# Two staging slots for the projected queries in phase A, with a store semaphore for each slot

A Trainium2 kernel in raw Bass, reviewed for correctness before it was run.

## The reference

~~~python
import numpy as np
import jax
import jax.numpy as jnp
def _softmax(x, axis=-1):
    return jax.nn.softmax(x, axis=axis)
def _gelu(x):
    return jax.nn.gelu(x, approximate=True)
def _silu(x):
    return jax.nn.silu(x)
def _sigmoid(x):
    return jax.nn.sigmoid(x)
def _layernorm(x, axis=-1, eps=1e-05):
    m = jnp.mean(x, axis=axis, keepdims=True)
    v = jnp.var(x, axis=axis, keepdims=True)
    return (x - m) / jnp.sqrt(v + eps)
def _scatter_add(tgt, idx, src, axis=0):
    return tgt.at[idx].add(src)
def _segment_sum(src, seg, n):
    return jax.ops.segment_sum(src, seg, n)
kernel_name = 'mk_perceiver_d1_seqx_r2_20d557'
def setup_inputs(seed: int=0):
    np.random.seed(seed)
    _w = jnp.asarray
    def _rec_inputs():
        import jax
        import jax.numpy as jnp
        _rk = jax.random.key(seed)
        x = -0.0002928 + 1 * jax.random.normal(jax.random.fold_in(_rk, 1), (128, 32, 512), jnp.float32)
        _lenS = 32 - jax.random.randint(jax.random.fold_in(_rk, 7), (128,), 0, max(1, 32 // 4) + 1, jnp.int32)
        _lenS2 = 257 - jax.random.randint(jax.random.fold_in(_rk, 8), (128,), 0, max(1, 257 // 4) + 1, jnp.int32)
        _ctx_1024P = jax.random.normal(jax.random.fold_in(_rk, 11), (128, 16, 512), jnp.float32)
        _ctx_1024c = jax.random.dirichlet(jax.random.fold_in(_rk, 511), 0.3 * jnp.ones((16,), jnp.float32), (128, 257))
        _ctx_1024t = jnp.einsum('bsk,bkd->bsd', _ctx_1024c, _ctx_1024P)
        _ctx_1024t = _ctx_1024t * jax.lax.rsqrt(jnp.mean(jnp.square(_ctx_1024t)) + 1e-12) * 0.953939
        ctx_1024 = -1.39393e-06 + 0.999914 * (_ctx_1024t + 0.3 * jax.random.normal(jax.random.fold_in(_rk, 611), (128, 257, 512), jnp.float32))
        _validS = jnp.arange(32)[None, :] < _lenS[:, None]
        _validS2 = jnp.arange(257)[None, :] < _lenS2[:, None]
        _causal = jnp.tril(jnp.ones((32, 32), dtype=bool))
        mask_BxSxS2_ik0 = jnp.where(jnp.broadcast_to(_validS2[:, None, :], (128, 32, 257)), 0, 1).astype(jnp.int32)
        return (x, ctx_1024, mask_BxSxS2_ik0)
    x, ctx_1024, mask_BxSxS2_ik0 = _rec_inputs()
    def _L0_xattn_setup():
        import jax, jax.numpy as jnp
        import numpy as np
        import math
        B, S, D, H = (2, 1024, 512, 16)
        DK = D // H
        def _split_heads(x):
            b, s, _ = x.shape
            return x.reshape(b, s, H, DK).transpose(0, 2, 1, 3)
        key = jax.random.key(seed)
        ks = jax.random.split(key, 12)
        s = 1.0 / math.sqrt(D)
        inp = {'query': jax.random.normal(ks[0], (B, S, D), jnp.float32), 'key': jax.random.normal(ks[1], (B, S, D), jnp.float32), 'value': jax.random.normal(ks[2], (B, S, D), jnp.float32), 'mask': jnp.tril(jnp.ones((S, S), jnp.int32))[None].repeat(B, axis=0), 'Wq': jax.random.normal(ks[3], (D, D), jnp.float32) * s, 'bq': jnp.zeros((D,), jnp.float32), 'Wk': jax.random.normal(ks[4], (D, D), jnp.float32) * s, 'bk': jnp.zeros((D,), jnp.float32), 'Wv': jax.random.normal(ks[5], (D, D), jnp.float32) * s, 'bv': jnp.zeros((D,), jnp.float32), 'Wo': jax.random.normal(ks[6], (D, D), jnp.float32) * s, 'bo': jnp.zeros((D,), jnp.float32)}
        return inp
    _L0_xattn_all = _L0_xattn_setup()
    _L0_xattn_in = {k: v for k, v in _L0_xattn_all.items() if k in ('Wq', 'bq', 'Wk', 'bk', 'Wv', 'bv', 'Wo', 'bo')}
    del _L0_xattn_all
    def _L0_attn_setup():
        import jax, jax.numpy as jnp
        import numpy as np
        B, T, D, H = (1, 2048, 512, 16)
        DK = D // H
        SCALE = 1.0 / float(np.sqrt(DK))
        NEG = -1000000000.0
        key = jax.random.key(seed)
        k1, k2, k3 = jax.random.split(key, 3)
        x = jax.random.normal(k1, (B, T, D), dtype=jnp.float32)
        Wqkv = jax.random.normal(k2, (3 * D, D), dtype=jnp.float32) * 0.02
        Wout = jax.random.normal(k3, (D, D), dtype=jnp.float32) * 0.02
        return {'x': x, 'Wqkv': Wqkv, 'Wout': Wout}
    _L0_attn_all = _L0_attn_setup()
    _L0_attn_in = {k: v for k, v in _L0_attn_all.items() if k in ('Wqkv', 'Wout')}
    del _L0_attn_all
    def _L0_ffn_setup():
        import jax, jax.numpy as jnp
        import numpy as np
        NUM_OPS, B, T, D = (8, 8, 256, 512)
        key = jax.random.key(seed)
        k1, k2, k3, k4 = jax.random.split(key, 4)
        x = jax.random.normal(k1, (B, T, D), dtype=jnp.float32)
        W = jax.random.normal(k2, (NUM_OPS, D, D), dtype=jnp.float32) * 0.02
        b = jnp.zeros((NUM_OPS, D), dtype=jnp.float32)
        logits = 0.001 * jax.random.normal(k3, (NUM_OPS,), dtype=jnp.float32)
        u = jax.random.uniform(k4, (NUM_OPS,), dtype=jnp.float32, minval=1e-06, maxval=1.0 - 1e-06)
        return {'x': x, 'W': W, 'b': b, 'logits': logits, 'u': u}
    _L0_ffn_all = _L0_ffn_setup()
    _L0_ffn_in = {k: v for k, v in _L0_ffn_all.items() if k in ('W', 'b', 'logits', 'u')}
    del _L0_ffn_all
    return {'x': x, 'ctx_1024': ctx_1024, 'mask_BxSxS2_ik0': mask_BxSxS2_ik0, 'L0_xattn_Wq': _L0_xattn_in['Wq'], 'L0_xattn_bq': _L0_xattn_in['bq'], 'L0_xattn_Wk': _L0_xattn_in['Wk'], 'L0_xattn_bk': _L0_xattn_in['bk'], 'L0_xattn_Wv': _L0_xattn_in['Wv'], 'L0_xattn_bv': _L0_xattn_in['bv'], 'L0_xattn_Wo': _L0_xattn_in['Wo'], 'L0_xattn_bo': _L0_xattn_in['bo'], 'L0_attn_Wqkv': _L0_attn_in['Wqkv'], 'L0_attn_Wout': _L0_attn_in['Wout'], 'L0_ffn_W': _L0_ffn_in['W'], 'L0_ffn_b': _L0_ffn_in['b'], 'L0_ffn_logits': _L0_ffn_in['logits'], 'L0_ffn_u': _L0_ffn_in['u']}
def reference(x, ctx_1024, mask_BxSxS2_ik0, L0_xattn_Wq, L0_xattn_bq, L0_xattn_Wk, L0_xattn_bk, L0_xattn_Wv, L0_xattn_bv, L0_xattn_Wo, L0_xattn_bo, L0_attn_Wqkv, L0_attn_Wout, L0_ffn_W, L0_ffn_b, L0_ffn_logits, L0_ffn_u):
    import jax
    import jax.numpy as jnp
    def _L0_xattn_ref(query, key, value, mask, Wq, bq, Wk, bk, Wv, bv, Wo, bo):
        import jax, jax.numpy as jnp
        import numpy as np
        import math
        B, S, D, H = (2, 1024, 512, 16)
        DK = D // H
        def _split_heads(x):
            b, s, _ = x.shape
            return x.reshape(b, s, H, DK).transpose(0, 2, 1, 3)
        q = _split_heads(query @ Wq + bq)
        k = _split_heads(key @ Wk + bk)
        v = _split_heads(value @ Wv + bv)
        scores = jnp.einsum('bhqd,bhkd->bhqk', q, k) / math.sqrt(DK)
        scores = jnp.where(mask[:, None, :, :] == 0, jnp.float32(-1000000000.0), scores)
        p = jax.nn.softmax(scores, axis=-1)
        x = jnp.einsum('bhqk,bhkd->bhqd', p, v)
        x = x.transpose(0, 2, 1, 3).reshape(query.shape[0], -1, D)
        return x @ Wo + bo
    def _L0_attn_ref(x, Wqkv, Wout):
        import jax, jax.numpy as jnp
        import numpy as np
        B, T, D, H = (1, 2048, 512, 16)
        DK = D // H
        SCALE = 1.0 / float(np.sqrt(DK))
        NEG = -1000000000.0
        b, t, d = x.shape
        qkv = jnp.einsum('btd,ed->bte', x, Wqkv)
        qkv = qkv.reshape(b, t, 3, H, DK).transpose(2, 0, 3, 1, 4)
        q, k, v = (qkv[0], qkv[1], qkv[2])
        scores = jnp.einsum('bhtd,bhsd->bhts', q, k) * SCALE
        scores = jnp.clip(scores, -10.0, 10.0)
        mask = jnp.triu(jnp.full((t, t), NEG, dtype=scores.dtype), k=1)
        scores = scores + mask[None, None, :, :]
        attn = jax.nn.softmax(scores, axis=-1)
        out = jnp.einsum('bhts,bhsd->bhtd', attn, v)
        out = out.transpose(0, 2, 1, 3).reshape(b, t, d)
        return jnp.einsum('btd,ed->bte', out, Wout)
    def _L0_ffn_ref(x, W, b, logits, u):
        import jax, jax.numpy as jnp
        import numpy as np
        NUM_OPS, B, T, D = (8, 8, 256, 512)
        gumbel = -jnp.log(-jnp.log(u))
        idx = jnp.argmax(jax.nn.log_softmax(logits) + gumbel)
        out = jnp.einsum('btd,de->bte', x, W[idx]) + b[idx]
        return out
    x = x + _L0_xattn_ref(_layernorm(x, axis=-1), ctx_1024, ctx_1024, mask_BxSxS2_ik0, L0_xattn_Wq, L0_xattn_bq, L0_xattn_Wk, L0_xattn_bk, L0_xattn_Wv, L0_xattn_bv, L0_xattn_Wo, L0_xattn_bo)
    x = x + _L0_attn_ref(_layernorm(x, axis=-1), L0_attn_Wqkv, L0_attn_Wout)
    x = x + _L0_ffn_ref(_layernorm(x, axis=-1), L0_ffn_W, L0_ffn_b, L0_ffn_logits, L0_ffn_u)
    return x
_drawn_inputs = setup_inputs
def setup_inputs(seed=0):
    import zlib
    import numpy as np
    out = dict(_drawn_inputs(seed))
    spreads = {'L0_xattn_bq': (0.0, 0.343),
     'L0_xattn_bk': (0.0, 0.8),
     'L0_xattn_bv': (0.0, 0.1),
     'L0_xattn_bo': (0.0, 0.1),
     'L0_ffn_b': (0.0, 0.1)}
    factors = {}
    for name, (base, spread) in spreads.items():
        noise = np.random.default_rng([zlib.crc32(name.encode()), seed]).standard_normal(out[name].shape)
        drawn = base * np.exp(spread * noise) if base else spread * noise
        out[name] = jnp.asarray(drawn.astype(out[name].dtype))
    for name, factor in factors.items():
        out[name] = (out[name] * factor).astype(out[name].dtype)
    return out
~~~

## The kernel before

This version passed the check below.

Parts that the change does not touch are left out, as marked.

~~~python
import math
from contextlib import ExitStack
import concourse.bass as bass
from concourse import mybir
F32 = mybir.dt.float32
F32R = mybir.dt.float32r
I32 = mybir.dt.int32
U32 = mybir.dt.uint32
ALU = mybir.AluOpType
ACT = mybir.ActivationFunctionType
AX = mybir.AxisListType
P = 128
B, S, D, H = 128, 32, 512, 16
DK = D // H
KEYS = 257
NK = KEYS - 1
C = D // P
HG = P // DK
TOK = B * S
SUP = 512
NSUP = TOK // SUP
TILES = SUP // P
PAIRS = B // 2
QUADS = B // 4
OPS = 8
SCALE = float(DK) ** -0.5
EPS = 1e-5
MASKED = -1e30
FAR = 3.0e38
def wait(eng, sem, value):
    if not (isinstance(value, int) and value <= 0):
        eng.wait_ge(sem, value)
def product3(eng, out, w_hi, w_lo, m_hi, m_lo):
    last = None
    for c in range(C):
        for k, (w, m) in enumerate(((w_hi, m_hi), (w_hi, m_lo), (w_lo, m_hi))):
            last = eng.matmul(out, w(c), m(c), start=(c == 0 and k == 0), stop=(c == C - 1 and k == 2))
    return last
def inverse_deviation(dve, x, w, step_sem, base):
    stats, mv, small = w["stats"], w["mv"], w["small"]
# ... lines 41 to 49 left out
    dve.wait_ge(step_sem, base + 2)
    dve.tensor_scalar(v, mv[:, :, 1], EPS, None, ALU.add).then_inc(step_sem, 1)
    dve.wait_ge(step_sem, base + 3)
    dve.tensor_scalar(y.bitcast(I32), v.bitcast(I32), -0.5, MAGIC, ALU.mult, ALU.add).then_inc(step_sem, 1)
# ... lines 54 to 69 left out
MAGIC = 1597463007.0
NEWTON = 3
LN_STEPS = 4 + 3 * NEWTON
def split_context(dve, w, p, par, h):
    raw = w["ctx"][:, par, h]
    keys = slice(h * NK, (h + 1) * NK)
    for c in range(C):
        i = dve.tensor_scalar(w["split_hi"][:, par, c, keys], raw[:, c, 0:NK], raw[:, c, NK:KEYS],
                              None, ALU.subtract)
    i.then_inc(w["cx_hi_done"], 1)
    dve.wait_ge(w["cx_hi_done"], p * 2 + (h + 1))
# ... lines 81 to 91 left out
def self_weight_low(dve, w, n):
    dve.wait_ge(w["w_hi_done"], n + 1)
    dve.tensor_tensor(w["c_lo"][n].rearrange("p c n -> p (c n)"), w["staging"][n].rearrange("p c n -> p (c n)"),
                      w["c_hi"][n].bitcast(F32).rearrange("p c n -> p (c n)"),
                      ALU.subtract).then_inc(w["w_lo_done"], 1)
def phase_a(nc, io, w, scr):
    with ExitStack() as ctx:
        def sb(name, shape, dt=F32):
            return ctx.enter_context(nc.sbuf_tensor("a_" + name, shape, dt))
        def sem(name):
            return ctx.enter_context(nc.semaphore("a_" + name))
        raw = sb("raw", [P, 4, C, D])
        wq_hi = sb("wq_hi", [P, C, D], F32R)
        wq_lo = sb("wq_lo", [P, C, D], F32R)
        last_t = sb("last_t", [P, C, B])
        bq = sb("bq", [P, C])
        bqs = sb("bqs", [P, C])
        bv = sb("bv", [P, C])
        x = sb("x", [P, 2, TILES, D])
        xt_hi, xt_lo = w["split_hi"], w["split_lo"]
        q = w["v"][:, 1].rearrange("p (a b) n -> p a (b n)", a=1).rearrange("p a (b g t) -> p (a b) g t", g=C, t=64)
        pick = sb("pick", [1, 8, OPS])
        best = sb("best", [1, OPS])
        ps = ctx.enter_context(nc.psum_tensor("a_ps", [P, 8, 512], F32))
        PROJ, TRN, VL = (0, 1), (2, 3), 4
        weights_in = [sem(f"weights_in{k}") for k in range(4)]
        consts_in, last_in, pick_in = sem("consts_in"), sem("last_in"), sem("pick_in")
        pick_act, pick_dve = sem("pick_act"), sem("pick_dve")
        x_in = [sem("x_in0"), sem("x_in1")]
        hi_done, lo_done = sem("hi_done"), sem("lo_done")
        bqs_done = sem("bqs_done")
        vl_mm, vl_done = sem("vl_mm"), sem("vl_done")
        step_sem, xn_done = sem("ln_step"), sem("xn_done")
        transposed = sem("transposed")
        xt_hi_done, xt_lo_done = sem("xt_hi_done"), sem("xt_lo_done")
        q_mm, q_evac = sem("q_mm"), sem("q_evac")
        q_stored = w["q_stored"]
        block = ctx.enter_context(nc.Block())
        hi = (wq_hi, w["wk_hi"], w["wv_hi"], w["wo_hi"])
        lo = (wq_lo, w["wk_lo"], w["wv_lo"], w["wo_lo"])
        @block.sync
        def _(sp):
            def load(s, par):
                wait(sp, transposed, 4 * (s - 1))
                sp.dma_start(x[:, par], io["x"][s].rearrange("t p n -> p t n")).then_inc(x_in[par], 16)
            def store(s):
                sp.wait_ge(q_evac, s * 4 + 4)
                sp.dma_start(scr["q"][s].rearrange("a p n -> p a n"),
                             q.rearrange("p a g t -> p a (g t)")).then_inc(q_stored, 16)
            load(0, 0)
            sp.dma_start(pick[:, 0, :], io["logits"]).then_inc(pick_in, 16)
            sp.dma_start(pick[:, 1, :], io["u"]).then_inc(pick_in, 16)
            names = ("Wq", "Wk", "Wv", "Wo")
            sp.dma_start(raw[:, 0], io["Wq"]).then_inc(weights_in[0], 16)
            sp.dma_start(bq[:], io["bq"]).then_inc(consts_in, 16)
            sp.dma_start(bv[:], io["bv"]).then_inc(consts_in, 16)
            sp.dma_start(w["bk"][:], io["bk"]).then_inc(consts_in, 16)
            load(1, 1)
            for k in (2, 1, 3):
                sp.dma_start(raw[:, k], io[names[k]]).then_inc(weights_in[k], 16)
            sp.dma_start(last_t[:], io["ctx_last"]).then_inc(last_in, 16)
            load(2, 0)
            load(3, 1)
            store(0)
            load(4, 0)
            store(1)
            with sp.Fori(1, NSUP // 2 - 2) as i:
                load(i * 2 + 3, 1)
                store(i * 2)
                load(i * 2 + 4, 0)
                store(i * 2 + 1)
            load(NSUP - 1, 1)
            store(NSUP - 4)
            load_context(sp, io, w, 0, 0)
            store(NSUP - 3)
            load_context(sp, io, w, 1, 1)
            store(NSUP - 2)
            store(NSUP - 1)
            sp.wait_ge(q_stored, 16 * (NSUP - 1))
        CHUNKS_AFTER = ((0, 1), (2, 3), (), ())
        def steps(eng, step, before_last):
            step(0, 0)
            step(1, 1)
            with eng.Fori(1, NSUP // 2 - 1) as i:
                step(i * 2, 0)
                step(i * 2 + 1, 1)
            step(NSUP - 2, 0, norm=False)
            before_last()
            step(NSUP - 1, 1, norm=False, turn=False)
        @block.scalar
        def _(act):
            def high(s, par, c):
                act.wait_ge(transposed, s * 4 + (c + 1))
                if c == 0:
                    wait(act, q_mm, (s - 1) * 4)
                act.copy(xt_hi[:, par, c, :], ps[:, TRN[c % 2], :]).then_inc(xt_hi_done, 1)
            def weight(k):
                act.wait_ge(weights_in[k], 16)
                act.copy(hi[k][:], raw[:, k]).then_inc(hi_done, 1)
            def step(s, par, norm=True, turn=True):
                if isinstance(s, int) and s < 2:
                    weight((2, 1)[s])
                for g in range(C):
                    act.wait_ge(q_mm, s * 4 + (g + 1))
                    if g == 0:
                        wait(act, q_stored, s * 16)
                    act.activation(q[:, :, g, :], ps[:, PROJ[g % 2], :].rearrange("p (a t) -> p a t", t=64),
                                   ACT.Identity, bias=bqs[:, g:g + 1], scale=SCALE).then_inc(q_evac, 1)
                    if turn:
                        for c in CHUNKS_AFTER[g]:
                            high(s + 1, 1 - par, c)
            def select():
                act.wait_ge(pick_in, 32)
                act.activation(pick[:, 6, :], pick[:, 1, :], ACT.Ln).then_inc(pick_act, 1)
                act.wait_ge(pick_act, 1)
                act.activation(pick[:, 1, :], pick[:, 6, :], ACT.Ln, scale=-1.0).then_inc(pick_act, 1)
                act.wait_ge(pick_dve, 2)
                act.activation(pick[:, 4, :], pick[:, 0, :], ACT.Exp, bias=pick[:, 3, 0:1],
                               accum_out=pick[:, 5, 0:1]).then_inc(pick_act, 1)
                act.wait_ge(pick_act, 3)
                act.activation(pick[:, 6, 0:1], pick[:, 5, 0:1], ACT.Ln).then_inc(pick_act, 1)
            select()
            weight(0)
            for c in range(C):
                high(0, 0, c)
            act.wait_ge(bqs_done, 1)
            steps(act, step, lambda: weight(3))
        @block.vector
        def _(dve):
            def ln_start(s, par, nth):
                dve.wait_ge(x_in[par], nth * 16)
                inverse_deviation(dve, x[:, par], w, step_sem, s * LN_STEPS)
            def ln_end(s, par):
                normalise(dve, x[:, par], x[:, par], w, xn_done, step_sem, s * LN_STEPS)
            def lows(s, par, chunks=range(C)):
                for c in chunks:
                    dve.wait_ge(xt_hi_done, s * 4 + (c + 1))
                    dve.tensor_tensor(xt_lo[:, par, c, :], ps[:, TRN[c % 2], :], xt_hi[:, par, c, :].bitcast(F32),
                                      ALU.subtract).then_inc(xt_lo_done, 1)
            def step(s, par, norm=True):
                if norm:
                    ln_start(s + 2, par, s // 2 + 2 if isinstance(s, int) else nth[0])
                lows(s + 1, 1 - par, (0, 1))
                if norm:
                    ln_end(s + 2, par)
                lows(s + 1, 1 - par, (2, 3))
            def last_values():
                dve.wait_ge(vl_mm, 1)
                for g in range(C):
                    i = dve.tensor_scalar(w["v_last"][:, :, g], ps[:, VL, g * B:(g + 1) * B], bv[:, g:g + 1],
                                          None, ALU.add)
                i.then_inc(vl_done, 1)
            def largest_logit():
                dve.wait_ge(pick_in, 32)
                dve.tensor_reduce(pick[:, 2, 0:1], pick[:, 0, :], AX.X, ALU.max).then_inc(pick_dve, 1)
                dve.wait_ge(pick_dve, 1)
                dve.tensor_scalar(pick[:, 3, 0:1], pick[:, 2, 0:1], -1.0, None, ALU.mult).then_inc(pick_dve, 1)
            def select():
                dve.wait_ge(pick_act, 4)
# ... lines 251 to 257 left out
                dve.max_index(w["choice"][:], best[:], pick[:, 4, :]).then_inc(pick_dve, 1)
            nth = [None]
            largest_logit()
            ln_start(0, 0, 1)
            ln_end(0, 0)
            select()
            dve.wait_ge(consts_in, 48)
            dve.tensor_scalar(bqs[:], bq[:], SCALE, None, ALU.mult).then_inc(bqs_done, 1)
            lows(0, 0)
            ln_start(1, 1, 1)
# ... lines 268 to 274 left out
            step(NSUP - 2, 0, norm=False)
            last_values()
            dve.wait_ge(q_mm, (NSUP - 1) * 4)
            dve.wait_ge(w["ctx_in"][0], 32)
# ... lines 279 to 281 left out
        def _(pe):
# ... lines 283 to 290 left out
            def step(s, par, norm=True, turn=True):
                pe.wait_ge(xt_lo_done, s * 4 + 4)
                for g in range(C):
                    wait(pe, q_evac, s * 4 + (g - 1))
                    product3(pe, ps[:, PROJ[g % 2], :],
                             lambda c: wq_hi[:, c, g * P:(g + 1) * P], lambda c: wq_lo[:, c, g * P:(g + 1) * P],
                             lambda c: xt_hi[:, par, c, :], lambda c: xt_lo[:, par, c, :]).then_inc(q_mm, 1)
                    if turn:
                        for c in CHUNKS_AFTER[g]:
                            turn_chunk(s + 1, 1 - par, c)
            def last_values():
                pe.wait_ge(weights_in[2], 16)
                pe.wait_ge(last_in, 16)
                for g in range(C):
                    for c in range(C):
                        i = pe.matmul(ps[:, VL, g * B:(g + 1) * B], raw[:, 2, c, g * P:(g + 1) * P],
                                      last_t[:, c, :], start=(c == 0), stop=(c == C - 1))
                i.then_inc(vl_mm, 1)
            pe.wait_ge(w["ident_ready"], 2)
            for c in range(C):
                turn_chunk(0, 0, c)
            pe.wait_ge(lo_done, 1)
            steps(pe, step, last_values)
        @block.gpsimd
        def _(pool):
            pool.memset(w["ident"][:], 0.0).then_inc(w["ident_ready"], 1)
            pool.wait_ge(w["ident_ready"], 1)
            pool.affine_select(out=w["ident"][:], in_=w["ident"][:], compare_op=ALU.not_equal, fill=1.0,
                               base=0, pattern=[[-1, P]], channel_multiplier=1).then_inc(w["ident_ready"], 1)
            for n, k in enumerate((0, 2, 1, 3)):
                pool.wait_ge(hi_done, n + 1)
                pool.tensor_tensor(lo[k][:], raw[:, k], hi[k][:].bitcast(F32), ALU.subtract).then_inc(lo_done, 1)
def phase_b(nc, io, w, scr):
    with ExitStack() as ctx:
        def sb(name, shape, dt=F32):
            return ctx.enter_context(nc.sbuf_tensor("b_" + name, shape, dt))
        def sem(name):
            return ctx.enter_context(nc.semaphore("b_" + name))
        cx_hi, cx_lo = w["split_hi"], w["split_lo"]
        kt_hi = sb("kt_hi", [P, 2, C, 2, KEYS + 1], F32R)
        kt_lo = sb("kt_lo", [P, 2, C, 2, KEYS + 1], F32R)
# ... lines 332 to 351 left out
        ps = ctx.enter_context(nc.psum_tensor("b_ps", [P, 8, 512], F32))
        PROJ, SC, PT, OUT = (0, 1), (2, 3, 4), (5, 6), 7
# ... lines 354 to 365 left out
        ot_hi_done, ot_done = sem("ot_hi_done"), sem("ot_done")
        op_mm, xb_done, x2_done, x2_stored = sem("op_mm"), sem("xb_done"), sem("x2_done"), w["x2_stored"]
        block = ctx.enter_context(nc.Block())
        SCORES_AFTER = ((0, (0, 1)), (0, (2, 3)), (1, (0, 1)), (1, (2, 3)))
        def bank(g, h, par):
            return SC[(h * C + g + (2 if par else 0)) % 3]
        FIRST, LAST = 1, PAIRS // 2 - 1
        @block.sync
        def _(sp):
            def load_ctx(p, par):
                wait(sp, cx_done, (p - 1) * 2)
                load_context(sp, io, w, p, par)
            def load_small(p, par):
                wait(sp, mask_ready, p)
                for j in range(HG):
                    sp.dma_start(mask_raw[j * S:(j + 1) * S], io["mask"][p]).then_inc(mask_in, 16)
                wait(sp, qb_ready, (p - 1) * 8)
                sp.dma_start(qt[:, par], scr["q_pairs"][p]).then_inc(q_in[par], 16)
            def residual_in(k):
                wait(sp, x2_done, k)
                sp.dma_start(x[:], io["x_tiles"][k]).then_inc(x_in, 16)
            def result_out(k):
                sp.wait_ge(x2_done, k + 1)
                sp.dma_start(scr["x2"][k], x2[:]).then_inc(x2_stored, 16)
            def quad_io(k):
                residual_in(k)
                result_out(k)
            sp.dma_start(bo[:], io["bo"].partition_broadcast(P)).then_inc(bo_in, 16)
            load_small(0, 0)
            sp.wait_ge(w["q_stored"], 16 * NSUP)
            for p in range(3):
                load_ctx(p + 2, p % 2)
                load_small(p + 1, 1 - p % 2)
            quad_io(0)
            with sp.Fori(FIRST, LAST - 1) as i:
                load_ctx(i * 2 + 3, 1)
                load_small(i * 2 + 2, 0)
                load_ctx(i * 2 + 4, 0)
                load_small(i * 2 + 3, 1)
                quad_io(i)
            load_ctx(PAIRS - 1, 1)
            load_small(PAIRS - 2, 0)
            load_small(PAIRS - 1, 1)
            sp.wait_ge(cx_done, (PAIRS - 1) * 2)
            sp.wait_ge(x2_stored, 16 * TILES)
            sp.dma_start(w["xl"], scr["x2_sup"][0]).then_inc(w["xl_in"], 16)
            quad_io(QUADS - 2)
            residual_in(QUADS - 1)
# ... lines 414 to 446 left out
            expand(p, 1, 0, PAIRS // 2)
            expand(p, 1, 1, PAIRS // 2)
        @block.scalar
        def _(act):
            def step(p, par, attend=True, project=True, ahead=True):
                def evac(n):
                    if not project:
                        return
                    act.wait_ge(proj_mm, p * 8 + (n + 1))
                    if n < 4:
                        if n == 0:
                            wait(act, sc_mm, (p - 1) * 8)
                        act.activation(kt_hi[:, par, n, :, 0:NK], ps[:, PROJ[n % 2], :].rearrange(
                            "p (h k) -> p h k", h=2), ACT.Identity, bias=w["bk"][:, n:n + 1]).then_inc(k_hi_done, 1)
                    else:
                        if n == 4:
                            wait(act, pv_mm, (p - 1) * 2)
                            if isinstance(p, int) and p == 1:
                                act.wait_ge(w["q_stored"], 16 * NSUP)
                        act.copy(v[:, par, n - 4, :], ps[:, PROJ[n % 2], :]).then_inc(v_done, 1)
                def exps(h, groups):
                    if not attend:
                        return
                    b = (p - 1) * 2 + h
                    if groups[0] == 0:
                        wait(act, pt_mm, (b - 1) * 2)
                    for g in groups:
                        act.wait_ge(masked, b * 4 + (g + 1))
                        act.activation(pr[:, h, g, :], sm[:, h, g, :], ACT.Exp, bias=low[:, h, g:g + 1],
                                       scale=-1.0, accum_out=rsum[:, h, g:g + 1]).then_inc(exp_done, 1)
                def pt_out(h):
                    if not attend:
                        return
                    b = (p - 1) * 2 + h
                    for kc in range(2):
                        act.wait_ge(pt_mm, b * 2 + (kc + 1))
                        if kc == 0:
# ... lines 484 to 507 left out
        def _(dve):
            def split(p, par, h):
# ... lines 510 to 512 left out
                split_context(dve, w, p, par, h)
            loop = [None]
            def in_count(p):
                return 32 * (p // 2 + 1) if isinstance(p, int) else loop[0] * 32 + 64
            def step(p, par, attend=True, project=True, ahead=True):
                def mask_rows(h, groups):
                    if not attend:
                        return
                    b = (p - 1) * 2 + h
                    if groups[0] == 0:
# ... lines 523 to 531 left out
                def k_low(n):
                    if not project:
                        return
                    dve.wait_ge(k_hi_done, p * 4 + (n + 1))
                    dve.scalar_tensor_tensor(kt_lo[:, par, n, :, 0:NK], ps[:, PROJ[n % 2], :].rearrange(
                        "p (h k) -> p h k", h=2), w["bk"][:, n:n + 1], kt_hi[:, par, n, :, 0:NK].bitcast(F32),
                        ALU.add, ALU.subtract).then_inc(k_done, 1)
                def norm(h):
                    if not attend:
                        return
                    b = (p - 1) * 2 + h
                    dve.wait_ge(exp_done, b * 4 + 4)
                    dve.reciprocal(rinv[:, h, :], rsum[:, h, :]).then_inc(inv_done, 1)
                    dve.wait_ge(inv_done, b + 1)
                    for g in range(C):
                        i = dve.tensor_scalar(pr[:, h, g, 0:NK], pr[:, h, g, 0:NK], rinv[:, h, g:g + 1], None,
                                              ALU.mult)
                    i.then_inc(norm_done, 1)
                def out(h):
                    if not attend:
                        return
                    b = (p - 1) * 2 + h
                    at = (2 * (1 - par) + h) * S
# ... lines 555 to 558 left out
                def quad_out():
                    k = p // 2 - 1 if isinstance(p, int) else loop[0]
                    dve.wait_ge(o_done, k * 4 + 4)
                    wait(dve, op_mm, k)
# ... lines 563 to 570 left out
                    dve.wait_ge(xb_done, k + 1)
                    wait(dve, x2_stored, k * 16)
                    dve.wait_ge(op_mm, k + 1)
                    dve.tensor_tensor(x2[:], ps[:, OUT, :], x[:], ALU.add).then_inc(x2_done, 1)
# ... lines 575 to 606 left out
            with dve.Fori(FIRST, LAST) as i:
                loop[0] = i
                step(i * 2 + 1, 1)
                step(i * 2 + 2, 0)
# ... lines 611 to 613 left out
        def _(pe):
            def step(p, par, attend=True, project=True, ahead=True):
                def project_block(n):
                    if not project:
                        return
                    if n == 0:
                        pe.wait_ge(cx_done, p * 2 + 2)
                    if n < 2:
                        wait(pe, v_done, p * 4 + (n - 1))
                    elif n < 6:
                        pe.wait_ge(k_done, p * 4 + (n - 1))
                    else:
                        pe.wait_ge(v_done, p * 4 + (n - 5))
                    out = ps[:, PROJ[n % 2], :]
                    if n < 4:
                        r = slice(n * P, (n + 1) * P)
                        i = product3(pe, out, lambda c: w["wk_hi"][:, c, r], lambda c: w["wk_lo"][:, c, r],
                                     lambda c: cx_hi[:, par, c, :], lambda c: cx_lo[:, par, c, :])
                    else:
                        r = slice((n - 4) * P, (n - 3) * P)
                        i = product3(pe, out, lambda c: cx_hi[:, par, c, r], lambda c: cx_lo[:, par, c, r],
                                     lambda c: w["wv_hi"][:, c, :], lambda c: w["wv_lo"][:, c, :])
                    i.then_inc(proj_mm, 1)
                def scores(h, groups):
                    if not attend:
                        return
                    b = (p - 1) * 2 + h
                    if groups[0] == 0:
# ... lines 642 to 644 left out
                    for g in groups:
                        first = par == 0 and h == 0 and g == 0
                        wait(pe, masked, b * 4 if first else b * 4 + (g - 2))
                        out = ps[:, bank(g, h, par), 0:KEYS + 1]
                        k_hi, k_lo = kt_hi[:, 1 - par, g, h, :], kt_lo[:, 1 - par, g, h, :]
# ... lines 650 to 652 left out
                def transposes(h):
                    if not attend:
                        return
                    b = (p - 1) * 2 + h
                    pe.wait_ge(norm_done, b + 1)
# ... lines 658 to 663 left out
                def values(h):
                    if not attend:
                        return
                    b = (p - 1) * 2 + h
                    pe.wait_ge(pt_evac, b * 2 + 2)
                    pe.wait_ge(v_done, p * 4)
                    wait(pe, o_done, b)
                    if par == 1 and h == 0:
                        wait(pe, x2_done, p // 2 if isinstance(p, int) else loop[0])
                    for g in range(C):
                        for kc in range(2):
# ... lines 675 to 680 left out
                def out_projection():
                    k = p // 2 - 1 if isinstance(p, int) else loop[0]
                    pe.wait_ge(ot_done, k + 1)
                    product3(pe, ps[:, OUT, :], lambda c: ot_hi[:, c, :], lambda c: ot_lo[:, c, :],
                             lambda c: w["wo_hi"][:, c, :], lambda c: w["wo_lo"][:, c, :]).then_inc(op_mm, 1)
                for n in range(4):
                    project_block(n)
# ... lines 688 to 696 left out
                if attend and par == 0:
                    out_projection()
            loop = [None]
            step(0, 0, attend=False)
            pe.wait_ge(bk_ready, 4)
            step(1, 1)
            step(2, 0)
            with pe.Fori(FIRST, LAST) as i:
                loop[0] = i
                step(i * 2 + 1, 1)
                step(i * 2 + 2, 0)
            step(PAIRS - 1, 1)
            step(PAIRS, 0, project=False)
def phase_c(nc, io, w, scr):
    with ExitStack() as ctx:
        def sb(name, shape, dt=F32):
            return ctx.enter_context(nc.sbuf_tensor("c_" + name, shape, dt))
        def sem(name):
            return ctx.enter_context(nc.semaphore("c_" + name))
# ... lines 716 to 727 left out
        E_LOW, E_HIGH = math.exp(-10.0), math.exp(10.0)
# ... lines 729 to 731 left out
        ps = ctx.enter_context(nc.psum_tensor("c_ps", [P, 8, 512], F32))
        PROJ, TRN, SC, OT, DEN = (0, 1), (2, 3), (4, 5), (6, 2), (7, 3)
# ... lines 734 to 750 left out
        LAG = 3
        def steps(eng, step):
            step(0, prev=False)
            step(1)
# ... lines 755 to 758 left out
        def _(sp):
# ... lines 760 to 762 left out
            def load_res(s):
                wait(sp, stored, s * 16)
                sp.dma_start(res, scr["x2_sup"][s]).then_inc(res_in, 16)
            def store(s):
                sp.wait_ge(y_done, s * 4 + 4)
                sp.dma_start(io["out"][s], res).then_inc(stored, 16)
# ... lines 769 to 779 left out
            sp.dma_start(xn3[:], io["W"][choice]).then_inc(w_in[4], 16)
            sp.wait_ge(w["x2_stored"], 16 * QUADS)
            sp.dma_start(bf[:], io["b"][choice].partition_broadcast(P)).then_inc(bf_in, 16)
            steps(sp, step)
# ... lines 784 to 786 left out
        def _(pool):
# ... lines 788 to 804 left out
            def step(s, prev=True, more=True):
# ... lines 806 to 811 left out
                for t in range(TILES):
# ... lines 813 to 817 left out
                    o_low(t)
            steps(pool, step)
            add_bias(NSUP - 1)
        @block.scalar
        def _(act):
# ... lines 823 to 827 left out
            def step(s, prev=True, more=True):
                def evac(n):
                    act.wait_ge(qkv_mm, s * 12 + (n + 1))
                    bank = ps[:, PROJ[n % 2], :]
                    if n < 4:
                        if n == 0:
# ... lines 834 to 840 left out
                    elif n < 8:
                        i = act.copy(k[:, n - 4, :], bank)
                    else:
                        i = act.copy(v[:, n - 8, :], bank)
                    i.then_inc(qkv_evac, 1)
# ... lines 846 to 863 left out
                if not prev:
                    act.wait_ge(w_lo_done, 4)
                for n in range(16):
                    act.wait_ge(sc_mm, s * 16 + (n + 1))
# ... lines 868 to 877 left out
            for c in range(C):
                high(0, c, t2_mm, t2_hi, xt2_hi, None, 0)
            self_weight_high(act, w, 2)
            steps(act, step)
            for c in range(C):
                high(NSUP - 1, c, t3_mm, t3_hi, xt3_hi, out_mm, NSUP * 4)
        @block.vector
        def _(dve):
# ... lines 886 to 896 left out
            def ffn_add(s, t):
                if t == 0:
                    dve.wait_ge(xb_done, s + 1)
                dve.wait_ge(ffn_mm, s * 4 + (t + 1))
                dve.tensor_tensor(res[:, t, :], ps[:, PROJ[t % 2], :], res[:, t, :], ALU.add).then_inc(y_done, 1)
            def step(s, prev=True, more=True):
                def divide(n):
# ... lines 904 to 938 left out
                for t in range(TILES):
                    dve.wait_ge(out_mm, s * 4 + (t + 1))
                    dve.tensor_tensor(res[:, t, :], ps[:, PROJ[t % 2], :], res[:, t, :],
                                      ALU.add).then_inc(x3_done, 1)
            for c in range(C):
                low(0, c, t2_hi, t2_lo, xt2_hi, xt2_lo)
            self_weight_low(dve, w, 2)
            steps(dve, step)
            ln3(NSUP - 1)
            for c in range(C):
# ... lines 949 to 952 left out
        def _(pe):
# ... lines 954 to 962 left out
            def tile_product(s, t, x_hi, x_lo, n, mm, done, before, count):
                if t < 2:
                    pe.wait_ge(before, count + (t - 1))
                else:
                    pe.wait_ge(done, s * 4 + (t - 1))
                r = slice(t * P, (t + 1) * P)
                product3(pe, ps[:, PROJ[t % 2], :], lambda c: x_hi[:, c, r], lambda c: x_lo[:, c, r],
                         lambda c: w_hi[n][:, c, :], lambda c: w_lo[n][:, c, :]).then_inc(mm, 1)
            def step(s, prev=True, more=True):
                pe.wait_ge(t2_lo, s * 4 + 4)
                for n in range(12):
                    if not prev and n in (0, 8):
                        pe.wait_ge(w_lo_done, 2 + n // 8)
                    if n >= 2:
                        pe.wait_ge(qkv_evac, s * 12 + (n - 1))
                    else:
                        wait(pe, x3_done, s * 4 + (n - 1))
                    out = ps[:, PROJ[n % 2], :]
                    if n < 8:
                        r = slice((n % 4) * P, (n % 4 + 1) * P)
                        i = product3(pe, out, lambda c: w_hi[n // 4][:, c, r], lambda c: w_lo[n // 4][:, c, r],
                                     lambda c: xt2_hi[:, c, :], lambda c: xt2_lo[:, c, :])
                    else:
                        r = slice((n - 8) * P, (n - 7) * P)
                        i = product3(pe, out, lambda c: xt2_hi[:, c, r], lambda c: xt2_lo[:, c, r],
                                     lambda c: w_hi[2][:, c, :], lambda c: w_lo[2][:, c, :])
                    i.then_inc(qkv_mm, 1)
                    if prev and 0 <= n - TURN3 < C:
# ... lines 991 to 1028 left out
                if not prev:
                    pe.wait_ge(w_lo_done, 5)
                for t in range(TILES):
                    pe.wait_ge(o_lo, s * 4 + (t + 1))
                    if prev:
                        tile_product(s, t, xt3_hi, xt3_lo, 3, out_mm, x3_done, y_done, s * 4)
                    else:
                        tile_product(s, t, xt3_hi, xt3_lo, 3, out_mm, x3_done, qkv_evac, s * 12 + 12)
            for c in range(C):
                turn_chunk(0, c, xl, xn2_done, t2_mm, t2_lo)
            steps(pe, step)
            for c in range(C):
                turn_chunk(NSUP - 1, c, xn3, xn3_done, t3_mm, t3_lo)
# ... lines 1042 to 1044 left out
def program(nc, io):
    scr_q = nc.dram_tensor("q_scratch", [PAIRS, P, C * 64], F32, kind="Internal").ap()
    scr_x2 = nc.dram_tensor("x2_scratch", [QUADS, P, D], F32, kind="Internal").ap()
# ... lines 1048 to 1053 left out
    with ExitStack() as ctx:
        def sb(name, shape, dt=F32):
            return ctx.enter_context(nc.sbuf_tensor(name, shape, dt))
        def sem(name):
            return ctx.enter_context(nc.semaphore(name))
        w = {"ident": sb("ident", [P, P]), "choice": sb("choice", [1, OPS], U32),
             "split_hi": sb("split_hi", [P, 2, C, SUP], F32R), "split_lo": sb("split_lo", [P, 2, C, SUP], F32R),
             "stats": sb("stats", [P, TILES, 6]), "mv": sb("mv", [P, TILES, 2]),
             "small": sb("small", [P, 3, TILES]), "gate": sb("gate", [1, 1])}
        for name in ("wk", "wv", "wo"):
            for part in ("hi", "lo"):
                w[f"{name}_{part}"] = sb(f"{name}_{part}", [P, C, D], F32R)
        raw = sb("raw", [P, 2, 2 * C * KEYS])
        w["ctx"] = raw[:].rearrange("p a (h c k) -> p a h c k", h=2, c=C)
        w["xl"], w["res"] = (raw[:, k, 0:TILES * D].rearrange("p (t n) -> p t n", n=D) for k in range(2))
        w["c_hi"], w["c_lo"] = ((w[f"wk_{part}"][:], w[f"wv_{part}"][:]) for part in ("hi", "lo"))
        w["v"] = sb("v", [P, 2, 4, D])
        w["row"] = sb("row", [P, D])
        w["staging"] = (w["res"], w["v"][:, 0])
        for name in ("ident_ready", "cx_hi_done", "cx_done", "xl_in", "xn2_done", "ln2_step", "w_hi_done",
                     "w_lo_done", "q_stored", "x2_stored"):
            w[name] = sem(name)
        w["ctx_in"] = [sem("ctx_in0"), sem("ctx_in1")]
        w["w_in"] = [sem(f"w_in{n}") for n in range(5)]
        with ExitStack() as cross:
            w["v_last"] = cross.enter_context(nc.sbuf_tensor("v_last", [P, B, C], F32))
            w["bk"] = cross.enter_context(nc.sbuf_tensor("bk", [P, C], F32))
            phase_a(nc, io, w, scr)
            phase_b(nc, io, w, scr)
        phase_c(nc, io, w, scr)
def kernel(**inputs):
    import numpy as np
    import concourse.bacc as bacc
    from concourse.bass_utils import run_bass_kernel_spmd
    a = {n: np.asarray(v) for n, v in inputs.items()}
    ctx = a["ctx_1024"]
    arrays = {
        "x": a["x"].reshape(TOK, D),
        "ctx": ctx.reshape(B, KEYS, C, P).transpose(0, 3, 2, 1),
        "ctx_last": ctx[:, NK].reshape(B, C, P).transpose(2, 1, 0),
        "mask": a["mask_BxSxS2_ik0"].reshape(PAIRS, 2, S, KEYS).transpose(0, 2, 1, 3),
        "wqkv": a["L0_attn_Wqkv"].reshape(3, D, D).transpose(0, 2, 1),
# ... lines 1096 to 1106 left out
    t = {n[:-5]: nc.dram_tensor(n, v.shape, mybir.dt.from_np(v.dtype), kind="ExternalInput").ap()
         for n, v in arrays.items()}
    out = nc.dram_tensor("out_dram", (TOK, D), F32, kind="ExternalOutput").ap()
# ... lines 1110 to 1119 left out
    r = run_bass_kernel_spmd(nc, [arrays], core_ids=[0])
    return r.results[0]["out_dram"].reshape(B, S, D)
~~~

## The change

Phase A evacuates each scaled query block into a staging area inside `w["v"]` and stores it to DRAM scratch. The change uses both halves of `w["v"]` as alternating slots, so that ScalarE can fill one slot while the DMA still drains the other. Each slot has its own completion semaphore, `q_stored[0]` or `q_stored[1]`. ScalarE waits only for the earlier store of the slot it is about to overwrite. SP waits for the last store of slot 0 at the end of phase A, and phase B waits for the last store of slot 1 before it reuses that slot or reads the scratch beyond pair 0.

~~~diff
--- before.py
+++ after.py
@@ -108,9 +108,9 @@
         bqs = sb("bqs", [P, C])
         bv = sb("bv", [P, C])
         x = sb("x", [P, 2, TILES, D])
         xt_hi, xt_lo = w["split_hi"], w["split_lo"]
-        q = w["v"][:, 1].rearrange("p (a b) n -> p a (b n)", a=1).rearrange("p a (b g t) -> p (a b) g t", g=C, t=64)
+        q = w["v"][:].rearrange("p s b (a g t) -> p s (b a) g t", g=C, t=64)
         pick = sb("pick", [1, 8, OPS])
         best = sb("best", [1, OPS])
         ps = ctx.enter_context(nc.psum_tensor("a_ps", [P, 8, 512], F32))
         PROJ, TRN, VL = (0, 1), (2, 3), 4
@@ -133,12 +133,12 @@
         def _(sp):
             def load(s, par):
                 wait(sp, transposed, 4 * (s - 1))
                 sp.dma_start(x[:, par], io["x"][s].rearrange("t p n -> p t n")).then_inc(x_in[par], 16)
-            def store(s):
+            def store(s, par):
                 sp.wait_ge(q_evac, s * 4 + 4)
                 sp.dma_start(scr["q"][s].rearrange("a p n -> p a n"),
-                             q.rearrange("p a g t -> p a (g t)")).then_inc(q_stored, 16)
+                             q[:, par].rearrange("p a g t -> p a (g t)")).then_inc(q_stored[par], 16)
             load(0, 0)
             sp.dma_start(pick[:, 0, :], io["logits"]).then_inc(pick_in, 16)
             sp.dma_start(pick[:, 1, :], io["u"]).then_inc(pick_in, 16)
             names = ("Wq", "Wk", "Wv", "Wo")
@@ -151,29 +151,31 @@
                 sp.dma_start(raw[:, k], io[names[k]]).then_inc(weights_in[k], 16)
             sp.dma_start(last_t[:], io["ctx_last"]).then_inc(last_in, 16)
             load(2, 0)
             load(3, 1)
-            store(0)
+            store(0, 0)
             load(4, 0)
-            store(1)
+            store(1, 1)
             with sp.Fori(1, NSUP // 2 - 2) as i:
                 load(i * 2 + 3, 1)
-                store(i * 2)
+                store(i * 2, 0)
                 load(i * 2 + 4, 0)
-                store(i * 2 + 1)
+                store(i * 2 + 1, 1)
             load(NSUP - 1, 1)
-            store(NSUP - 4)
+            store(NSUP - 4, 0)
             load_context(sp, io, w, 0, 0)
-            store(NSUP - 3)
+            store(NSUP - 3, 1)
             load_context(sp, io, w, 1, 1)
-            store(NSUP - 2)
-            store(NSUP - 1)
-            sp.wait_ge(q_stored, 16 * (NSUP - 1))
+            store(NSUP - 2, 0)
+            store(NSUP - 1, 1)
+            sp.wait_ge(q_stored[0], 16 * (NSUP // 2))
+            sp.wait_ge(q_stored[1], 16 * (NSUP // 2 - 1))
         CHUNKS_AFTER = ((0, 1), (2, 3), (), ())
-        def steps(eng, step, before_last):
+        def steps(eng, step, before_last, loop):
             step(0, 0)
             step(1, 1)
             with eng.Fori(1, NSUP // 2 - 1) as i:
+                loop[0] = i
                 step(i * 2, 0)
                 step(i * 2 + 1, 1)
             step(NSUP - 2, 0, norm=False)
             before_last()
@@ -193,10 +195,10 @@
                     weight((2, 1)[s])
                 for g in range(C):
                     act.wait_ge(q_mm, s * 4 + (g + 1))
                     if g == 0:
-                        wait(act, q_stored, s * 16)
-                    act.activation(q[:, :, g, :], ps[:, PROJ[g % 2], :].rearrange("p (a t) -> p a t", t=64),
+                        wait(act, q_stored[par], stored_before(s))
+                    act.activation(q[:, par, :, g, :], ps[:, PROJ[g % 2], :].rearrange("p (a t) -> p a t", t=64),
                                    ACT.Identity, bias=bqs[:, g:g + 1], scale=SCALE).then_inc(q_evac, 1)
                     if turn:
                         for c in CHUNKS_AFTER[g]:
                             high(s + 1, 1 - par, c)
@@ -214,9 +216,12 @@
             weight(0)
             for c in range(C):
                 high(0, 0, c)
             act.wait_ge(bqs_done, 1)
-            steps(act, step, lambda: weight(3))
+            loop = [None]
+            def stored_before(s):
+                return s // 2 * 16 if isinstance(s, int) else loop[0] * 16
+            steps(act, step, lambda: weight(3), loop)
         @block.vector
         def _(dve):
             def ln_start(s, par, nth):
                 dve.wait_ge(x_in[par], nth * 16)
@@ -309,9 +314,9 @@
             pe.wait_ge(w["ident_ready"], 2)
             for c in range(C):
                 turn_chunk(0, 0, c)
             pe.wait_ge(lo_done, 1)
-            steps(pe, step, last_values)
+            steps(pe, step, last_values, [None])
         @block.gpsimd
         def _(pool):
             pool.memset(w["ident"][:], 0.0).then_inc(w["ident_ready"], 1)
             pool.wait_ge(w["ident_ready"], 1)
@@ -391,9 +396,9 @@
                 residual_in(k)
                 result_out(k)
             sp.dma_start(bo[:], io["bo"].partition_broadcast(P)).then_inc(bo_in, 16)
             load_small(0, 0)
-            sp.wait_ge(w["q_stored"], 16 * NSUP)
+            sp.wait_ge(w["q_stored"][1], 16 * (NSUP // 2))
             for p in range(3):
                 load_ctx(p + 2, p % 2)
                 load_small(p + 1, 1 - p % 2)
             quad_io(0)
@@ -461,9 +466,9 @@
                     else:
                         if n == 4:
                             wait(act, pv_mm, (p - 1) * 2)
                             if isinstance(p, int) and p == 1:
-                                act.wait_ge(w["q_stored"], 16 * NSUP)
+                                act.wait_ge(w["q_stored"][1], 16 * (NSUP // 2))
                         act.copy(v[:, par, n - 4, :], ps[:, PROJ[n % 2], :]).then_inc(v_done, 1)
                 def exps(h, groups):
                     if not attend:
                         return
@@ -1070,11 +1075,12 @@
         w["v"] = sb("v", [P, 2, 4, D])
         w["row"] = sb("row", [P, D])
         w["staging"] = (w["res"], w["v"][:, 0])
         for name in ("ident_ready", "cx_hi_done", "cx_done", "xl_in", "xn2_done", "ln2_step", "w_hi_done",
-                     "w_lo_done", "q_stored", "x2_stored"):
+                     "w_lo_done", "x2_stored"):
             w[name] = sem(name)
         w["ctx_in"] = [sem("ctx_in0"), sem("ctx_in1")]
+        w["q_stored"] = [sem("q_stored0"), sem("q_stored1")]
         w["w_in"] = [sem(f"w_in{n}") for n in range(5)]
         with ExitStack() as cross:
             w["v_last"] = cross.enter_context(nc.sbuf_tensor("v_last", [P, B, C], F32))
             w["bk"] = cross.enter_context(nc.sbuf_tensor("bk", [P, C], F32))
~~~

## The check

The check is the build for the chip, then a run in the instruction-level simulator with its race detector on. The run must end, and the outputs must be finite and agree with the reference within bounds. The ways it can end:

A. it passes
B. a data race: two accesses to the same memory (SBUF, PSUM or DRAM) that nothing orders, a PSUM bank conflict among them
C. a semaphore race: a wait that different increments can meet, or an increment or clear that is not ordered with a wait and can change what the wait sees
D. deadlock or hang: instructions wait on each other for ever, whether the build finds the cycle, the simulator stops, or the run times out
E. NaN or inf turns up in an output or on the way
F. wrong values: finite, but they differ from the reference by more than the check allows
G. a read of memory that was never written or still holds another tile's data, or an access out of bounds
H. the build refuses the kernel: no space, an operand or instruction that the hardware rules do not allow, or a check of the builder such as low-precision accumulation
I. the chip stops the program with an error

## The review, before the run

**Layout.** `w["v"]` is [128, 2, 4, 512]. In `"p s b (a g t) -> p s (b a) g t"`, g=4 and t=64 give a=2. The merged dim (b a) has strides 512 and 256, so it collapses to 8 at stride 256.
- `q[:, par]` is [128, 8, 4, 64], the shape and strides of the old single slot.
- The store source is again [128, 8, 256] and the activation output again [128, 8, 64].
- The slots are disjoint 8 KiB ranges per partition. `scr["q"][s]` is a different 8-pair region for each s, so two stores in flight do not overlap in DRAM.

**Slot reuse.** NSUP is 8. ScalarE writes slot `par` after `wait(act, q_stored[par], stored_before(s))`.
- s=0 and s=1 need no wait, because the value is 0.
- Loop i=1..2: s=2i and s=2i+1 wait for 16·i. The stores already made on that slot number exactly i.
- s=6 waits for 48 on slot 0 (stores 0, 2, 4). s=7 waits for 48 on slot 1 (stores 1, 3, 5).
- The SP loop runs once (i=1) and issues stores 2 and 3. The literal calls give 4/0, 5/1, 6/0 and 7/1. Every parity matches s.

**Semaphore ambiguity.** Store s+2 on a semaphore needs `q_evac` from step s+2. ScalarE produces that only after seeing store s complete on the same semaphore. Two DMAs on one semaphore are therefore never both pending, and each threshold has one meaning. SP's last wait, `q_stored[1]` ≥ 48, comes while store 7 may be in flight. 48 was already reached through ScalarE's wait and `q_evac` 32, which is the same form the old wait had.

**Handover to phase B.** This is the place that deserves the least trust. Slot 0 is new territory, and ScalarE's first `v[:, 0]` evacuation at p=0 has no `q_stored` wait.
- SP ends phase A with `sp.wait_ge(q_stored[0], 16 * (NSUP // 2))`, which is 64. Stores 0, 2, 4 and 6 have finished reading slot 0 before SP leaves the block.
- The ordering then follows from the block boundary synchronising the engines. The earlier passing version already needs that. PE's first phase B product writes bank 0 after only `cx_done` 2. The last phase A read of bank 0 (s=7, g=2, the 31st `q_evac`) is not covered by PE's final phase A wait of 30. Without a barrier that version would have raced.
- Slot 1 may still be draining store 7. At p=1 ScalarE waits for `w["q_stored"][1]` ≥ 64 before it writes `v[:, 1]`.

**Scratch reads.** `load_small(0, 0)` reads pair 0, which comes from store 0 and is covered by the phase A wait. Later pairs follow SP's wait for `q_stored[1]` ≥ 64, and SP has already seen `q_stored[0]` at 64. All eight stores are covered.

**Orderings that the old wait might have carried.**
- `x` reuse goes by `transposed`.
- `xt_hi` reuse goes by `q_mm` at `(s-1)*4`.
- PROJ banks go by `q_evac`, and DVE follows `xt_hi_done`.
- None of these depended on a store having finished.

**Deadlock.** ScalarE's waits are only weaker than before, and SP's order of loads and stores is unchanged. SP's new wait for 64 follows the issue of store 6.

**Python scope.** `step` closes over `stored_before` and `loop`, both bound before `steps` runs. `steps` sets `loop[0]` inside the Fori, and ScalarE and PE both pass the new argument. Ints take the `s // 2 * 16` branch, including after the loop.

**Other users of `v[:, 0]`.** `w["staging"]` aliases it for self-attention weights. Its companion `w["res"]` lies in the context buffer, and the weight targets `wk_*`/`wv_*` are in use through phase B. That staging therefore belongs to phase B's tail, although its load lies in omitted lines.

**Resources and numerics.** One more semaphore, no more SBUF, unchanged arithmetic.

Chances: A 91%, B 4%, C 1%, D 1%, E 0.5%, F 1%, G 0.5%, H 1%, I 0%.

Forecast: A

## The result

The version passed the check.

## Which parts matter

Each of these was run through the same check:

- the change without its part at lines 137 to 172 (from `def store(s):`) of the kernel before: was refused by the build ("ValueError: Input dims and shape must have the same length. input_dims = [["p"], ["a"], ["g"], ["t"]], input_shape = [128, 2, 8, 4, 64] /   line 1086, in program: phase_a(nc, io, w, scr) /   line 132, in phase_a: @block.sync")

## Why

The change holds because each reuse of a slot is held back until the earlier store of that slot has completed. ScalarE may now write one half of `w["v"]` while the store of the other half is still reading.

**Reuse of a slot.** ScalarE writes `q[:, par, :, g, :]` after `wait(act, q_stored[par], stored_before(s))`. With NSUP = 8, `stored_before` gives 0 for s = 0 and 1, 16·i for s = 2i and 2i+1 with i = 1 and 2, and 48 for s = 6 and 7. Those values equal 16 times the stores issued earlier on that slot. SP issues s = 0 to 7 with slots 0, 1, 0, 1, 0, 1, 0, 1; its loop `sp.Fori(1, NSUP // 2 - 2)` runs once and supplies stores 2 and 3. A threshold one store too low would let ScalarE overwrite a slot that a DMA still reads (not run).

**One meaning per count.** Store s+2 waits for `q_evac` to reach (s+2)·4+4. ScalarE reaches that only after it has seen store s complete on the same semaphore, so two stores are never pending on one semaphore. The tempting slip is to keep a single `q_stored` and wait for one store fewer. Stores s and s+1 could then both be in flight, and increments of the later one could help meet the wait meant for the earlier one. The Trainium skill's page "DMA: Bandwidth & Descriptors" describes that hazard and asks for one semaphore per in-flight slot. That slip was not run here.

**Handover to phase B.** Slot 0 had no query data before. ScalarE's first `act.copy(v[:, par, n - 4, :], ...)` at p = 0 carries no `q_stored` wait. SP's `sp.wait_ge(q_stored[0], 16 * (NSUP // 2))` waits for 64, which covers stores 0, 2, 4 and 6, before SP leaves phase A. Store 7 may still be reading slot 1. At p = 1 ScalarE waits for `w["q_stored"][1]` to reach 64 before it writes there. With 48 instead of 64 on slot 0, that wait would no longer cover store 6 (not run).

The block boundary also protects slot 0, if it holds ScalarE until SP has finished. No printed line shows that. It is inferred from the earlier passing version: PE's first product of phase B reuses bank 0, while its last wait in phase A covers `q_evac` 30 and the last read of that bank is the 31st. That case pairs PE with ScalarE, so it does not show directly that ScalarE is held for SP.

**Scratch reads.** Pair 0 is loaded before the new phase B wait, and it belongs to store 0, which the wait for 64 on slot 0 already covers. Later loads follow both final counts.

**The view and the store.** The new `q` has five dimensions, [128, 2, 8, 4, 64]. The run without the part at lines 137 to 172 was refused because the four-name `rearrange` no longer fits that shape. This shows that the store in its old form does not fit the new view. It stopped at the build, so it says nothing of the waits.

The full version's pass, race detector included, supports the ordering as a whole. No run takes out a single wait, and none shows whether the second slot saves time.

## On a chip

The waits count full completions in steps of 16 with at most one store pending per semaphore, which is the form the Trainium skill's page "DMA: Bandwidth & Descriptors" asks for. No run on a chip is shown, so real store timing, the gain in overlap, and the inferred ordering at the block boundary remain open there.

## The review in hindsight

The forecast was right. The deciding step was to work out `stored_before(s)` for every s and match it to the stores issued on each slot, then to show that store s+2 cannot be issued before store s has been seen complete. The review also found a new exposure at the handover, slot 0 at p = 0 with no wait on ScalarE, and closed it with SP's wait for 64.

The last link of that closure, the synchronisation at the block boundary, was argued from the earlier version's reuse of bank 0 rather than from a line of code. It was called the least trusted place, which was fair. The review's reading of `q[:, par]` as [128, 8, 4, 64] agrees with the shape [128, 2, 8, 4, 64] of the whole view in the build message of the partial run.

## What to carry to other kernels

When one staging buffer becomes two, give each slot its own DMA semaphore and recount every threshold per slot, first trips, loop trips and tail included. Then look for every later user of the memory that the second slot newly occupies, and find what holds it back until the last transfer of that slot is done. A view that gains a dimension must be followed at every use; here a store left on the old form was refused by the build.
